# A change to a kernel

A Trainium2 kernel in raw Bass. Each change is traced through the code before it is run; then its result is given, and at the end why.

## The inputs

From the reference program:

~~~python
kernel_name = 'mk_vit_tower_cls_d1_tok_img512_r4_650008'
~~~

The reference program's inputs, by name, type and shape:

~~~text
x: float32 [64, 3, 224, 224]
cls_tok: float32 [1, 1, 128]
L0_tok_W_main: float32 [64, 768]
L0_tok_b_main: float32 [64]
L0_tok_W_sx: float32 [16, 768]
L0_tok_b_sx: float32 [16]
L0_tok_W_sy: float32 [16, 768]
L0_tok_b_sy: float32 [16]
L0_tok_ln_g: float32 [128]
L0_tok_ln_b: float32 [128]
L0_attn_w_qkv: float32 [384, 128]
L0_attn_w_proj: float32 [128, 128]
L0_attn_b_proj: float32 [128]
L0_ffn_router_w: float32 [64, 128]
L0_ffn_bias: float32 [64]
L0_ffn_shared_w_gate: float32 [2, 64, 128]
L0_ffn_shared_w_up: float32 [2, 64, 128]
L0_ffn_shared_w_down: float32 [2, 128, 64]
L0_ffn_w_gate: float32 [64, 64, 128]
L0_ffn_w_up: float32 [64, 64, 128]
L0_ffn_w_down: float32 [64, 128, 64]
~~~

## The kernel

This version passes the check below. Parts that the changes do not touch are left out, as marked.

~~~python
from contextlib import ExitStack
import concourse.bass as bass
from concourse import mybir
F32 = mybir.dt.float32
F32R = mybir.dt.float32r
BF16 = mybir.dt.bfloat16
ALU = mybir.AluOpType
ACT = mybir.ActivationFunctionType
AX_X = mybir.AxisListType.X
D = 128
HEADS, HD = 8, 16
PS, HP = 16, 8
GRID = 14
NTOK = 1 + GRID * GRID
PAIR = 2 * NTOK
COLS = PAIR + 2
T = 99
START = [0, T, NTOK, NTOK + T]
WIDTH = [T, NTOK - T, T, NTOK - T]
EXPERTS, TOPK, F = 64, 6, 64
ROUTED = EXPERTS // 2
UNITS = ROUTED + 1
EPS = 1e-5
GATE_EPS = 1e-9
LOWEST = -104.0
FILLER = -1e30
CHOSEN = 1.0
CREDITS_Y = 2
ROUTE_STEPS = 13
CONV_AT = {22: 1, 23: 2, 25: 1, 26: 2, 27: 1, 28: 1}
def vit_layer(nc, x, conv_w, conv_b, masks, perm, ident, cls_tok, ln_g, ln_b, w_qk, w_v, w_p, b_proj,
              w_r, b_r, w_gate, w_up, w_down, select, before, out):
    B = x.shape[0]
    PAIRS = B // 2
    CAPACITY = float(max(1, int(B * NTOK * TOPK * 2.0 / EXPERTS)))
    with ExitStack() as ctx:
        def sb(name, shape, dt=F32):
            return ctx.enter_context(nc.sbuf_tensor(name, shape, dt))
        def sem(name):
            return ctx.enter_context(nc.semaphore(name))
        def sems(name, n):
            return [sem(f"{name}{i}") for i in range(n)]
        gate_ps = ctx.enter_context(nc.psum_tensor("gate_ps", [128, 512], F32))
        up_ps = ctx.enter_context(nc.psum_tensor("up_ps", [128, 512], F32))
        share_ps = ctx.enter_context(nc.psum_tensor("share_ps", [128, 512], F32))
        y_ps = ctx.enter_context(nc.psum_tensor("y_ps", [128, 512], F32))
        A = ctx.enter_context(nc.psum_tensor("A", [128, 4, 512], F32))
        SCORES = A[0:T, 0:2, 0:PAIR].rearrange("p a (h k) -> p a h k", h=2)
# ... lines 49 to 67 left out
        up_lo = sb("up_lo", [128, UNITS, 128], F32R)
        down_sb = sb("down_sb", [128, UNITS, 128])
        stage = down_sb[:].rearrange("p u m -> p (u m)")
        select_sb = sb("select_sb", [128, ROUTED, 128], F32R)
        image = sb("image", [96, 2 * GRID, GRID * PS])
        raw = sb("raw", [128, COLS])
        pad_y = sb("pad_y", [128, 2, 16, 16])
        pad_x = sb("pad_x", [128, 2, 16, 16])
        bn = sb("bn", [T, 3, 4, 6])
        mv = sb("mv", [T, 3, 4, 2])
# ... lines 78 to 80 left out
        xn = sb("xn", [T, 4, 128])
        xT1 = sb("xT1", [128, COLS])
        q_sb = sb("q_sb", [128, 2, COLS])
        k_sb = sb("k_sb", [128, 2, 4, PAIR])
        v_sb = sb("v_sb", [T, 4, HEADS, 32])
        negmax = sb("negmax", [T, 8, 4])
        sums = sb("sums", [T, 4, HEADS])
# ... lines 88 to 90 left out
        prob = sb("prob", [T, 4, NTOK + 1])
        probT = sb("probT", [T, 2, 2, 4, T])
        heads = sb("heads", [128, 2, COLS])
# ... lines 94 to 96 left out
        xT2 = sb("xT2", [128, COLS])
# ... lines 98 to 108 left out
        slot = logit
        kept = marked[:, :, 0:EXPERTS]
        counts = sb("counts", [T, EXPERTS])
        share_tok = sb("share_tok", [T, 4, 128], F32R)
        share_sb = sb("share_sb", [128, PAIR], F32R)
        x_hi = sb("x_hi", [128, PAIR], F32R)
        x_lo = sb("x_lo", [128, PAIR], F32R)
        tanh = sb("tanh", [128, 2, PAIR])
        hidden = sb("hidden", [128, 3, PAIR])
# ... lines 118 to 120 left out
        stage_in = sem("stage_in")
        split_step = sem("split_step")
        presets = sem("presets")
        image_in = sem("image_in")
        conv_done = sem("conv_done")
        conv_read = sem("conv_read")
# ... lines 127 to 132 left out
        rstd_ready = sems("rstd_ready", 3)
# ... lines 134 to 137 left out
        h0_biased = sem("h0_biased")
# ... lines 139 to 142 left out
        qk_ready = sems("qk_ready", 4)
# ... lines 144 to 148 left out
        pt_done = [sems("pt_done_a", 8), sems("pt_done_b", 8)]
        pt_ready = [sems("pt_ready_a", 8), sems("pt_ready_b", 8)]
        pv_done = sems("pv_done", 8)
        pv_read = sems("pv_read", 8)
# ... lines 153 to 168 left out
        share_hi = sem("share_hi")
        share_tok_ready = sem("share_tok_ready")
# ... lines 171 to 176 left out
        up_done = sem("up_done")
        share_done = sem("share_done")
        tanh_done = sem("tanh_done")
        silu_done = sem("silu_done")
        gated_done = sem("gated_done")
        hidden_done = sem("hidden_done")
        y_done = sem("y_done")
        y_read = sem("y_read")
# ... lines 185 to 188 left out
        NCONST = 17
        x_view = x.rearrange("(p b) c (t y) x -> p c y b t x", b=2, y=PS)
        out_view = out.rearrange("(p b) t d -> p t b d", b=2)
        IMAGE = 12 * 16
        STORED = 2 * 16
        def combo(c):
            return c // 4, c // 2 % 2, c % 2
        def hold(eng, sem_, value):
            eng.wait_ge(sem_, value)
            eng.nop(nofuse=True)
        block = ctx.enter_context(nc.Block())
        @block.sync
        def _(sp):
            for dst, src in ((conv_sb[:], conv_w.rearrange("p (a b) -> p a b", a=HP)),
                             (conv_bias[:], conv_b), (mask_sb[:], masks), (perm_sb[:], perm),
                             (id_sb[:], ident), (cls_sb[:], cls_tok),
                             (wqk_sb[:], w_qk.rearrange("p (a b) -> p a b", a=4)), (wv_sb[:], w_v),
                             (wp_sb[:], w_p.rearrange("p (a b) -> p a b", a=2)), (wr_sb[:], w_r),
                             (before_f, before.rearrange("p (a b) -> p a b", a=2))):
                sp.dma_start(dst, src).then_inc(consts_in, 16)
            def load_image(p):
                for g in range(2):
                    w = GRID * PS - HP * g
                    for c in range(3):
                        for b in range(2):
                            sp.dma_start(image[48 * g + 16 * c:48 * g + 16 * c + 16, GRID * b:GRID * (b + 1), 0:w],
                                         x_view[p, c, :, b, :, HP * g:HP * g + w]).then_inc(image_in, 16)
            load_image(0)
            for dst, src in ((lng_sb, ln_g), (lnb_sb, ln_b), (bproj_sb, b_proj), (brout_sb, b_r)):
                sp.dma_start(dst[:], src).then_inc(consts_in, 16)
            sp.dma_start(stage, w_gate).then_inc(stage_in, 16)
            sp.wait_ge(split_step, 2)
            sp.dma_start(stage, w_up).then_inc(stage_in, 16)
            sp.wait_ge(split_step, 4)
            sp.dma_start(stage[:, 0:ROUTED * 128], select).then_inc(stage_in, 16)
            sp.wait_ge(split_step, 5)
            sp.dma_start(stage, w_down).then_inc(weights_in, 16)
            sp.wait_ge(conv_done, 1)
            load_image(1)
            def store(p):
                sp.wait_ge(out_added, p + 1 + CREDITS_Y)
                for half in range(2):
                    w = WIDTH[half]
                    sp.dma_start(out_view[p, T * half:T * half + w],
                                 out_sb[0:w].rearrange("t (b h) d -> t h b d", h=2)[:, half]
                                 ).then_inc(out_stored, 16)
                sp.wait_ge(out_stored, STORED * (p + 1))
                sp.sem_inc(out_free, 1)
            with sp.Fori(0, PAIRS - 2) as p:
                sp.wait_ge(conv_done, p + 2)
                load_image(p + 2)
                store(p)
            store(PAIRS - 2)
            store(PAIRS - 1)
        @block.tensor
        def _(pe):
            mm, tr = nc.tensor.matmul, nc.tensor.transpose
            ident_t = id_sb[0:T, 0:T]
            def conv(lo, hi):
                for px in range(lo, hi):
                    last = mm(A[:, 0, 0:2 * GRID * GRID].rearrange("p (t x) -> p t x", x=GRID),
                              conv_sb[:, px, :],
                              image[:].rearrange("p t (x q) -> p t x q", q=PS)[:, :, :, px],
                              start=(px == 0), stop=(px == HP - 1))
                return last
            def tokens_to_features(dst, src):
                for j in range(4):
                    w = WIDTH[j]
                    last = tr(dst[:, START[j]:START[j] + w], src[0:w, j, :], id_sb[0:w, 0:w])
                return last
            def scores(c):
                b, g, half = combo(c)
                j = 2 * b + half
                for r in range(4):
                    last = mm(SCORES[:, r // 2, r % 2], q_sb[:, g, START[j]:START[j] + T],
                              k_sb[:, g, r, NTOK * b:NTOK * (b + 1)], start=True, stop=True)
                last.then_inc(scores_done[c], 1)
            def transpose_probs(c, kt):
                for r in range(4):
                    last = tr(A[0:T, 2, T * r:T * (r + 1)], prob[:, r, T * kt:T * kt + T], ident_t)
                last.then_inc(pt_done[kt][c], 1)
            def weigh_values(c):
                b, g, half = combo(c)
                for r in range(4):
                    for kt in range(2):
                        w = WIDTH[kt]
                        last = mm(A[32 * r:32 * r + 32, 3, 0:T],
                                  v_sb[0:w, 2 * b + kt, 4 * g + r, :], probT[0:w, c % 2, kt, r, :],
                                  start=(kt == 0), stop=(kt == 1), tile_position=(0, 32 * r))
                last.then_inc(pv_done[c], 1)
            def conv_part(u, pixels):
                if u in CONV_AT:
                    lo = sum(n for at, n in CONV_AT.items() if at < u)
                    if lo == 0:
                        pe.wait_ge(image_in, pixels)
                    last = conv(lo, lo + CONV_AT[u])
                    if lo + CONV_AT[u] == HP:
                        last.then_inc(conv_done, 1)
            def attention(u, v):
                if u == 1:
                    pe.wait_ge(raw_ready, v)
                    for j in range(4):
                        last = tr(A[0:T, 1, 128 * j:128 * j + 128], raw[:, START[j]:START[j] + T], perm_sb[:])
                    last.then_inc(raw_t, 1)
                if u == 6:
# ... lines 294 to 296 left out
                if u in (7, 8):
                    if u == 7:
                        pe.wait_ge(xT1_ready, v)
                    for n in (2 * (u - 7), 2 * (u - 7) + 1):
                        mm(A[:, (3 + n) % 4, 0:PAIR], wqk_sb[:, n, :], xT1[:, 0:PAIR],
                           start=True, stop=True).then_inc(qk_done[n], 1)
                if u == 9:
                    pe.wait_ge(qk_ready[0], v)
                    for j in range(4):
                        last = mm(A[0:T, 3, 128 * j:128 * j + 128], xT1[:, START[j]:START[j] + T], wv_sb[:],
                                  start=True, stop=True)
                    last.then_inc(v_done, 1)
                if 11 <= u < 19:
                    c = u - 11
                    pe.wait_ge(exp_done[c], v)
                    if c:
                        pe.wait_ge(pt_ready[1][c - 1], v)
                    transpose_probs(c, 0)
                if 10 <= u < 18:
                    if u == 10:
                        for n in range(4):
                            pe.wait_ge(qk_ready[n], v)
                        pe.wait_ge(v_ready, v)
                    scores(u - 10)
                if 11 <= u < 19:
                    c = u - 11
                    pe.wait_ge(pt_ready[0][c], v)
                    transpose_probs(c, 1)
                if 12 <= u < 20:
                    c = u - 12
                    if c == 7:
                        pe.wait_ge(pt_ready[1][c], v)
                    if c:
                        pe.wait_ge(pv_read[c - 1], v)
                    weigh_values(c)
                if u == 20:
                    pe.wait_ge(rwide_ready, v)
                    for g in range(2):
# ... lines 335 to 360 left out
                if u == UNITS:
                    pe.wait_ge(share_tok_ready, v)
                    tokens_to_features(A[:, 3, :], share_tok[:].bitcast(F32)).then_inc(share_t, 1)
            def expert_in(i, n1, v):
                if i == 0:
                    pe.wait_ge(x_lo_ready, v)
                pe.wait_ge(silu_done, n1)
                for w, xs, s, e in ((gate_hi, x_lo, True, False), (gate_lo, x_hi, False, False),
                                    (gate_hi, x_hi, False, True)):
                    last = mm(gate_ps[:, 0:PAIR], w[:, i, :], xs[:], start=s, stop=e)
                last.then_inc(gate_done, 1)
                pe.wait_ge(gated_done, n1)
                for w, xs, s, e in ((up_hi, x_lo, True, False), (up_lo, x_hi, False, False),
                                    (up_hi, x_hi, False, True)):
                    last = mm(up_ps[:, 0:PAIR], w[:, i, :], xs[:], start=s, stop=e)
                last.then_inc(up_done, 1)
            def spread_share(i, n1, v):
                if i == 0:
                    pe.wait_ge(share_sb_ready, v)
                pe.wait_ge(hidden_done, n1)
                if i < ROUTED:
                    mm(share_ps[:, 0:PAIR], select_sb[:, i, :], share_sb[:], start=True, stop=True
                       ).then_inc(share_done, 1)
                else:
                    pe.nop().then_inc(share_done, 1)
            def expert_out(i):
                last = mm(y_ps[:, 0:PAIR], down_sb[:, i, :], hidden[:, i % 3, :],
                          start=(i == 0), stop=(i == UNITS - 1))
                if i == UNITS - 1:
                    last.then_inc(y_done, 1)
            def experts_and_attention(v, base, v_next, pixels):
                for i in range(UNITS):
                    expert_in(i, base + (i + 1), v)
                    if i >= 2:
                        expert_out(i - 2)
                    spread_share(i, base + (i + 1), v)
                    if v_next is not None:
                        attention(i, v_next)
                    if pixels is not None:
                        conv_part(i, pixels)
                expert_out(UNITS - 2)
                if v_next is not None:
                    attention(UNITS, v_next)
                pe.wait_ge(hidden_done, base + (UNITS + 1))
                expert_out(UNITS - 1)
                pe.wait_ge(y_read, v)
                for j in range(4):
                    last = tr(A[0:T, 2, 128 * j:128 * j + 128], y_sb[:, START[j]:START[j] + T], id_sb[:])
                last.then_inc(y_t, 1)
            pe.wait_ge(consts_in, 16 * 15)
            pe.wait_ge(presets, 5)
            pe.wait_ge(image_in, IMAGE)
            conv(0, HP).then_inc(conv_done, 1)
            for u in range(UNITS):
                attention(u, 1)
                conv_part(u, 2 * IMAGE)
            attention(UNITS, 1)
            pe.wait_ge(weights_in, 16)
            pe.wait_ge(split_step, 5)
            with pe.Fori(0, PAIRS - 2) as p:
                experts_and_attention(pe.snap(p + 1), pe.snap(p * UNITS), pe.snap(p + 2), IMAGE * (p + 3))
            experts_and_attention(PAIRS - 1, (PAIRS - 2) * UNITS, PAIRS, None)
            experts_and_attention(PAIRS, (PAIRS - 1) * UNITS, None, None)
        @block.scalar
        def _(act):
            go = nc.scalar.activation
            def patches(part, v):
                bank = A[:, 0, 0:2 * GRID * GRID]
                if part == 0:
                    act.wait_ge(conv_done, v)
                if part < 2:
                    pad = (pad_y, pad_x)[part]
                    for to, of in ((64, 96), (96, 64)):
                        go(pad[to:to + 32, :, 1:1 + GRID, 1:1 + GRID],
                           bank[of:of + 32].rearrange("p (b t x) -> p b t x", b=2, x=GRID), ACT.Copy,
                           scale=mask_sb[of:of + 32, part:part + 1])
                else:
                    go(raw[:, 0:PAIR].rearrange("p (b n) -> p b n", b=2)[:, :, 1:NTOK],
                       bank.rearrange("p (b n) -> p b n", b=2), ACT.Identity, bias=conv_bias[:, 0:1]
                       ).then_inc(conv_read, 1)
            def attention(u, v, v_conv):
                if u == 6:
                    act.wait_ge(xn1_t, v)
                    go(xT1[:, 0:PAIR], A[:, 2, 0:PAIR], ACT.Copy).then_inc(xT1_ready, 1)
                if u in (7, 8):
                    n = 2 * (u - 7) + 1
                    act.wait_ge(qk_done[n], v)
                    for r in range(4):
                        last = go(k_sb[32 * r:32 * r + 32, n // 2, r, :],
                                  A[32 * r:32 * r + 32, (3 + n) % 4, 0:PAIR], ACT.Copy)
                    last.then_inc(qk_ready[n], 1)
                if u == 9:
                    act.wait_ge(v_done, v)
                    go(v_sb[:, :, :, 0:HD], A[0:T, 3, :].rearrange("p (j h d) -> p j h d", j=4, h=HEADS), ACT.Copy
                       ).then_inc(v_ready, 1)
                if 11 <= u < 19:
                    c = u - 11
                    act.wait_ge(pt_done[0][c], v)
                    go(probT[:, c % 2, 0], A[0:T, 2, 0:4 * T].rearrange("p (r q) -> p r q", r=4), ACT.Copy
                       ).then_inc(pt_ready[0][c], 1)
                if 10 <= u < 18:
                    c = u - 10
                    b, g, half = combo(c)
                    act.wait_ge(max_ready[c], v)
                    if c:
                        act.wait_ge(pt_done[1][c - 1], v)
                    for r in range(4):
                        last = go(prob[:, r, 0:NTOK], SCORES[:, r // 2, r % 2], ACT.Exp,
                                  bias=negmax[:, c, r:r + 1],
                                  accum_out=sums[:, 2 * b + half, 4 * g + r:4 * g + r + 1])
                    last.then_inc(exp_done[c], 1)
                if u == 24:
                    act.wait_ge(xn2_t, v)
                    go(xT2[:, 0:PAIR], A[:, 1, 0:PAIR], ACT.Copy).then_inc(xT2_ready, 1)
                if u == 26:
                    act.wait_ge(shifted_ready, v)
                    go(expl[:], shifted[:, :, 0:EXPERTS], ACT.Exp).then_inc(expl_ready, 1)
                if 29 <= u < 32 and v_conv is not None:
                    patches(u - 29, v_conv)
            def expert(i, n2):
                act.wait_ge(gate_done, n2)
                go(tanh[:, i % 2, :], gate_ps[:, 0:PAIR], ACT.Tanh, scale=0.5).then_inc(tanh_done, 1)
            def hand_over(v, units):
                act.wait_ge(up_done, units)
                act.wait_ge(xT2_ready, v)
                go(x_hi[:], xT2[:, 0:PAIR], ACT.Copy).then_inc(x_hi_ready, 1)
            def take_shares(v):
                act.wait_ge(share_t, v)
                go(share_sb[:], A[:, 3, 0:PAIR], ACT.Copy).then_inc(share_sb_ready, 1)
            def read_y(v):
                act.wait_ge(y_done, v)
                go(y_sb[:, 0:PAIR], y_ps[:, 0:PAIR], ACT.Copy).then_inc(y_read, 1)
            act.wait_ge(consts_in, 16 * 15)
            act.wait_ge(presets, 5)
            act.sem_inc(tanh_done, 1)
            for part in range(3):
# ... lines 497 to 500 left out
            take_shares(1)
            def experts_and_attention(base, v, v_next, v_conv):
                for i in range(UNITS):
                    expert(i, base + (i + 2))
                    attention(i, v_next, v_conv)
                hand_over(v_next, base + (UNITS + 1))
                take_shares(v_next)
                read_y(v)
# ... lines 509 to 515 left out
        def _(dve):
            V = nc.vector
            def statistics(k, src, v):
                for j in range(4):
                    last = V.bn_stats(bn[:, k, j, :], src[:, j, :])
                last.then_inc(bn_done[k], 1)
                hold(dve, bn_done[k], v)
                for j in range(4):
                    last = V.bn_aggr(mv[:, k, j, :], bn[:, k, j, :])
                last.then_inc(var_ready[k], 1)
            def normalise(k, dst, src, v):
                dve.wait_ge(rstd_ready[k], v)
                for j in range(4):
                    last = V.tensor_scalar(dst[:, j, :], src[:, j, :], mv[:, k, j, 0:1], rstd[:, k, j:j + 1],
                                           ALU.subtract, ALU.mult)
                return last
            def attention(u, v, route):
# ... lines 533 to 543 left out
                if u in (7, 8):
                    n = 2 * (u - 7)
                    dve.wait_ge(qk_done[n], v)
                    V.tensor_scalar(q_sb[:, n // 2, 0:PAIR], A[:, (3 + n) % 4, 0:PAIR], HD ** -0.5, None, ALU.mult
                                    ).then_inc(qk_ready[n], 1)
                if 10 <= u < 18:
                    c = u - 10
                    dve.wait_ge(scores_done[c], v)
                    V.tensor_reduce(negmax[:, c, :].rearrange("p (a h) -> p a h", a=2), SCORES, AX_X, ALU.max,
                                    negate=True).then_inc(max_ready[c], 1)
                if 11 <= u < 19:
                    c = u - 11
                    dve.wait_ge(pt_done[1][c], v)
                    V.tensor_copy(probT[:, c % 2, 1], A[0:T, 2, 0:4 * T].rearrange("p (r q) -> p r q", r=4)
                                  ).then_inc(pt_ready[1][c], 1)
                if 12 <= u < 20:
                    c = u - 12
                    b, g, half = combo(c)
                    j = 2 * b + half
                    dve.wait_ge(pv_done[c], v)
                    V.tensor_copy(heads[:, g, START[j]:START[j] + WIDTH[j]], A[:, 3, 0:WIDTH[j]]
                                  ).then_inc(pv_read[c], 1)
                if u == 18:
                    dve.wait_ge(exp_done[7], v)
                    V.reciprocal(rinv[:], sums[:]).then_inc(rinv_done, 1)
# ... lines 569 to 576 left out
                if u == 20:
                    dve.wait_ge(rwide_t, v)
                    dve.wait_ge(pv_read[7], v)
                    for g in range(2):
                        last = V.tensor_tensor(heads[:, g, 0:PAIR], heads[:, g, 0:PAIR], A[:, g, 0:PAIR], ALU.mult)
                    last.then_inc(heads_ready, 1)
                if u == 21:
                    dve.wait_ge(proj_done, v)
                    dve.wait_ge(h0_biased, v)
                    dve.wait_ge(resid_copied, v)
                    V.tensor_tensor(h1[:].rearrange("p j d -> p (j d)"), A[0:T, 2, :],
# ... lines 588 to 593 left out
                if u == 25:
# ... lines 595 to 601 left out
                    V.tensor_tensor(logit[:], logit[:], lmax[:].unsqueeze(2).to_broadcast([T, 4, EXPERTS]),
                                    ALU.subtract).then_inc(route_step, 1)
                    dve.wait_ge(route_step, route + 3)
                    V.tensor_scalar(shifted[:, :, 0:EXPERTS], logit[:], LOWEST, None, ALU.max
# ... lines 606 to 634 left out
                if u == 29:
# ... lines 636 to 644 left out
                    dve.wait_ge(rden_ready, v)
                    V.tensor_tensor(slot[:], kept, rden[:].unsqueeze(2).to_broadcast([T, 4, EXPERTS]), ALU.mult
                                    ).then_inc(route_step, 1)
                if u == 30:
                    dve.wait_ge(route_step, route + 13)
                    V.tensor_copy(share_tok[:, :, 0:EXPERTS], slot[:]).then_inc(share_hi, 1)
                    dve.wait_ge(share_hi, v)
                    V.tensor_tensor(share_tok[:, :, EXPERTS:], slot[:], share_tok[:, :, 0:EXPERTS].bitcast(F32),
                                    ALU.subtract).then_inc(share_tok_ready, 1)
            def expert(i, n2):
                h = hidden[:, i % 3, :]
                dve.wait_ge(tanh_done, n2)
                V.scalar_tensor_tensor(h, tanh[:, i % 2, :], 1.0, gate_ps[:, 0:PAIR], ALU.add, ALU.mult
                                       ).then_inc(silu_done, 1)
                dve.wait_ge(silu_done, n2)
                dve.wait_ge(up_done, n2)
                V.tensor_tensor(h, h, up_ps[:, 0:PAIR], ALU.mult).then_inc(gated_done, 1)
                dve.wait_ge(gated_done, n2)
                if i < ROUTED:
                    dve.wait_ge(share_done, n2)
                    V.tensor_tensor(h, h, share_ps[:, 0:PAIR], ALU.mult).then_inc(hidden_done, 1)
                else:
                    V.tensor_scalar(h, h, 0.25, None, ALU.mult).then_inc(hidden_done, 1)
            def add_output(v):
                dve.wait_ge(y_t, v)
                dve.wait_ge(resid_copied, v + 1)
                dve.wait_ge(out_free, v + 1)
                V.tensor_tensor(out_sb[:].rearrange("p j d -> p (j d)"), A[0:T, 2, :],
                                resid[:].rearrange("p j d -> p (j d)"), ALU.add).then_inc(out_added, 1)
            for t in (raw[:], pad_y[:], pad_x[:], xT1[:], q_sb[:], k_sb[:], v_sb[:], prob[:], heads[:], xT2[:], counts[:]):
                V.memset(t, 0.0)
            V.memset(topr[:], FILLER)
            V.memset(shifted[:], FILLER)
# ... lines 678 to 690 left out
            for n, (hi, lo) in enumerate(((gate_hi, gate_lo), (up_hi, up_lo))):
                flat = hi[:].rearrange("p u m -> p (u m)")
                dve.wait_ge(stage_in, 16 * (n + 1))
                V.tensor_copy(flat, stage).then_inc(split_step, 1)
                dve.wait_ge(split_step, 2 * n + 1)
                V.tensor_tensor(lo[:].rearrange("p u m -> p (u m)"), stage, flat.bitcast(F32), ALU.subtract
                                ).then_inc(split_step, 1)
            dve.wait_ge(stage_in, 48)
            V.tensor_copy(select_sb[:].rearrange("p u m -> p (u m)"), stage[:, 0:ROUTED * 128]).then_inc(split_step, 1)
            for u in range(UNITS):
                attention(u, 1, 0)
            def experts_and_attention(base, v, v_next, route):
                for i in range(UNITS):
                    expert(i, base + (i + 2))
                    attention(i, v_next, route)
                add_output(v)
# ... lines 707 to 714 left out
        def _(pool):
            G = nc.gpsimd
            def root(k, v):
                hold(pool, var_ready[k], v)
                G.tensor_scalar(var_eps[:, k, :], mv[:, k, :, 1], EPS, None, ALU.add).then_inc(eps_added[k], 1)
                pool.wait_ge(eps_added[k], v)
                G.tensor_tensor(rstd[:, k, :], var_eps[:, k, :], half_neg[:], ALU.pow).then_inc(rstd_ready[k], 1)
            def neighbours(v):
                pool.wait_ge(conv_read, v)
                for pad, sem_, places in ((pad_y, raw_step, ((64, 2, 1), (96, 0, 1))),
                                          (pad_x, raw_ready, ((64, 1, 2), (96, 1, 0)))):
                    for at, dy, dx in places:
                        dst = raw[at:at + 32, 0:PAIR].rearrange("p (b n) -> p b n", b=2)[:, :, 1:NTOK].rearrange(
                            "p b (t x) -> p b t x", x=GRID)
                        last = G.tensor_tensor(dst, dst, pad[at:at + 32, :, dy:dy + GRID, dx:dx + GRID], ALU.add)
                    last.then_inc(sem_, 1)
                    pool.wait_ge(sem_, v)
            def attention(u, v, v_conv):
                if u == 1:
                    root(0, v)
                if u == 2:
                    pool.wait_ge(z_ready, v)
                    G.tensor_tensor(xn[:], xn[:], lng_sb[:].unsqueeze(1).to_broadcast([T, 4, 128]), ALU.mult
                                    ).then_inc(scaled, 1)
                    pool.wait_ge(scaled, v)
                    G.tensor_tensor(h0[:], xn[:], lnb_sb[:].unsqueeze(1).to_broadcast([T, 4, 128]), ALU.add).then_inc(shifted_h0, 1)
                    hold(pool, shifted_h0, v)
                    G.tensor_copy(h0[0:1, 2, :], cls_sb[:])
                    G.tensor_copy(h0[0:1, 0, :], cls_sb[:]).then_inc(h0_ready, 1)
                if u == 4:
                    root(1, v)
                if u == 5:
                    pool.wait_ge(xn1_ready, v)
                    G.tensor_tensor(h0[:], h0[:], bproj_sb[:].unsqueeze(1).to_broadcast([T, 4, 128]), ALU.add).then_inc(h0_biased, 1)
                if u == 22:
                    root(2, v)
                if u == 31 and v_conv is not None:
                    pool.wait_ge(rstd_ready[2], v)
                    neighbours(v_conv)
            def hand_over(v):
                pool.wait_ge(x_hi_ready, v)
                G.tensor_tensor(x_lo[:], xT2[:, 0:PAIR], x_hi[:].bitcast(F32), ALU.subtract).then_inc(x_lo_ready, 1)
                pool.wait_ge(h1_ready, v)
                hold(pool, out_added, v + 1)
                G.tensor_copy(resid[:], h1[:]).then_inc(resid_copied, 1)
            pool.wait_ge(consts_in, 16 * 15)
            pool.wait_ge(presets, 5)
            neighbours(1)
            for u in range(UNITS):
                attention(u, 1, 2)
            hand_over(1)
            with pool.Fori(0, PAIRS - 2) as p:
                v_next, v_conv = pool.snap(p + 2), pool.snap(p + 3)
                for i in range(UNITS):
                    attention(i, v_next, v_conv)
                hand_over(v_next)
            for i in range(UNITS):
                attention(i, PAIRS, None)
            hand_over(PAIRS)
def kernel(**inputs):
    import numpy as np
    import concourse.bacc as bacc
    from concourse.bass_utils import run_bass_kernel_spmd as run
    a = {k: np.asarray(v) for k, v in inputs.items()}
    f4 = np.float32
    P = PS
    main = a["L0_tok_W_main"].reshape(64, 3, P, 2, HP).transpose(3, 1, 2, 4, 0)
    sy = a["L0_tok_W_sy"].reshape(16, 3, P, 2, HP).transpose(3, 1, 2, 4, 0)
    sx = a["L0_tok_W_sx"].reshape(16, 3, P, 2, HP).transpose(3, 1, 2, 4, 0)
    conv = np.zeros((2, 3, P, HP, 128), f4)
    conv[..., 0:64] = main
    conv[:, :, HP:, :, 64:80] = sy[:, :, :HP]
    conv[1, ..., 80:96] = sx[0]
    conv[:, :, :HP, :, 96:112] = sy[:, :, HP:]
    conv[0, ..., 112:128] = sx[1]
    bm, bx, by = a["L0_tok_b_main"], a["L0_tok_b_sx"], a["L0_tok_b_sy"]
    conv_b = np.concatenate([bm, by, bx, by, bx]).reshape(128, 1)
    masks = np.zeros((4, 2, 16, 2), f4)
    masks[:, 0, :, 0] = 1
    masks[:, 1, :, 1] = 1
    perm = np.zeros((128, 128), f4)
    order = np.concatenate([np.arange(64), np.arange(96, 112), np.arange(64, 80), np.arange(112, 128),
                            np.arange(80, 96)])
    perm[np.arange(128), order] = 1
    qkv = a["L0_attn_w_qkv"].reshape(3, 2, 4, HD, D)
    w_qk = np.zeros((D, 2, 2, 4, 32), f4)
    w_qk[..., 0:HD] = qkv[0:2].transpose(4, 1, 0, 2, 3)
    w_p = np.zeros((2, 4, 32, D), f4)
    w_p[:, :, 0:HD, :] = a["L0_attn_w_proj"].T.reshape(2, 4, HD, D)
    def by_feature(routed, shared):
        return np.concatenate([routed.reshape(-1, D), shared.reshape(-1, D)]).T
    down = np.concatenate([a["L0_ffn_w_down"], a["L0_ffn_shared_w_down"]]).transpose(0, 2, 1)
    select = np.zeros((2, EXPERTS, EXPERTS, F), f4)
    select[:, np.arange(EXPERTS), np.arange(EXPERTS), :] = 0.5
    before = np.ones((T, 2, T), f4)
    before[:, 0, :] = np.triu(np.ones((T, T), f4), 1)
    arrays = {
        "x": a["x"], "conv_w": conv.reshape(96, HP * 128), "conv_b": conv_b, "masks": masks.reshape(128, 2),
        "perm": perm, "ident": np.eye(128, dtype=f4), "cls_tok": a["cls_tok"].reshape(1, D),
        "ln_g": np.broadcast_to(a["L0_tok_ln_g"], (T, D)), "ln_b": np.broadcast_to(a["L0_tok_ln_b"], (T, D)),
        "w_qk": w_qk.reshape(D, 512), "w_v": qkv[2].reshape(D, D).T,
        "w_p": w_p.reshape(2, 128, D).transpose(1, 0, 2).reshape(128, 256),
        "b_proj": np.broadcast_to(a["L0_attn_b_proj"], (T, D)),
        "w_r": a["L0_ffn_router_w"].T, "b_r": np.broadcast_to(a["L0_ffn_bias"], (T, EXPERTS)),
        "w_gate": by_feature(a["L0_ffn_w_gate"], a["L0_ffn_shared_w_gate"]),
        "w_up": by_feature(a["L0_ffn_w_up"], a["L0_ffn_shared_w_up"]),
        "w_down": down.reshape(UNITS, 128, D).transpose(1, 0, 2).reshape(128, UNITS * D),
        "select": select.reshape(128, EXPERTS * F), "before": before.reshape(T, 2 * T),
    }
    arrays = {k: np.ascontiguousarray(v) for k, v in arrays.items()}
    nc = bacc.Bacc("TRN2", target_bir_lowering=False, num_devices=1)
    args = [nc.dram_tensor(f"in_{k}", v.shape, mybir.dt.from_np(v.dtype), kind="ExternalInput").ap()
            for k, v in arrays.items()]
    shape = (a["x"].shape[0], NTOK, D)
    args.append(nc.dram_tensor("out_0", shape, F32, kind="ExternalOutput").ap())
    vit_layer(nc, **dict(zip(list(arrays) + ["out"], args)))
    r = run(nc, [{f"in_{k}": v for k, v in arrays.items()}], core_ids=[0])
    return r.results[0]["out_0"]
~~~

## The check

Each version is built for the chip and then run in the instruction-level simulator with its race detector on. The run must end, and the outputs must be finite and agree with the reference within bounds. A version can fail by a data race, a semaphore race, a deadlock, NaN or inf, wrong values, a read of memory that it has not written, or a refusal by the build. The simulator fills memory that was never written with NaN and refuses most reads of bytes that still belong to an earlier tile.

## Change 1, to the kernel above

~~~diff
--- before.py
+++ after.py
@@ -27,7 +27,8 @@
 CHOSEN = 1.0
 CREDITS_Y = 2
 ROUTE_STEPS = 13
-CONV_AT = {22: 1, 23: 2, 25: 1, 26: 2, 27: 1, 28: 1}
+CONV_AT = {1: 2, 2: 2, 3: 2, 4: 2}
+BY_POOL = [24, 25, 26, 27, 28, 29, 30, 31]
 def vit_layer(nc, x, conv_w, conv_b, masks, perm, ident, cls_tok, ln_g, ln_b, w_qk, w_v, w_p, b_proj,
               w_r, b_r, w_gate, w_up, w_down, select, before, out):
     B = x.shape[0]
@@ -68,7 +69,7 @@
         up_lo = sb("up_lo", [128, UNITS, 128], F32R)
         down_sb = sb("down_sb", [128, UNITS, 128])
         stage = down_sb[:].rearrange("p u m -> p (u m)")
-        select_sb = sb("select_sb", [128, ROUTED, 128], F32R)
+        select_sb = sb("select_sb", [128, EXPERTS], F32R)
         image = sb("image", [96, 2 * GRID, GRID * PS])
         raw = sb("raw", [128, COLS])
         pad_y = sb("pad_y", [128, 2, 16, 16])
@@ -81,7 +82,7 @@
         xn = sb("xn", [T, 4, 128])
         xT1 = sb("xT1", [128, COLS])
         q_sb = sb("q_sb", [128, 2, COLS])
-        k_sb = sb("k_sb", [128, 2, 4, PAIR])
+        k_sb = sb("k_sb", [128, 2, PAIR])
         v_sb = sb("v_sb", [T, 4, HEADS, 32])
         negmax = sb("negmax", [T, 8, 4])
         sums = sb("sums", [T, 4, HEADS])
@@ -177,6 +178,7 @@
         up_done = sem("up_done")
         share_done = sem("share_done")
         tanh_done = sem("tanh_done")
+        share_copied = sem("share_copied")
         silu_done = sem("silu_done")
         gated_done = sem("gated_done")
         hidden_done = sem("hidden_done")
@@ -220,11 +222,12 @@
             sp.wait_ge(split_step, 2)
             sp.dma_start(stage, w_up).then_inc(stage_in, 16)
             sp.wait_ge(split_step, 4)
-            sp.dma_start(stage[:, 0:ROUTED * 128], select).then_inc(stage_in, 16)
+            sp.dma_start(stage[:, 0:EXPERTS], select).then_inc(stage_in, 16)
             sp.wait_ge(split_step, 5)
             sp.dma_start(stage, w_down).then_inc(weights_in, 16)
-            sp.wait_ge(conv_done, 1)
-            load_image(1)
+            for p in (1, 2):
+                sp.wait_ge(conv_done, p)
+                load_image(p)
             def store(p):
                 sp.wait_ge(out_added, p + 1 + CREDITS_Y)
                 for half in range(2):
@@ -234,12 +237,12 @@
                                  ).then_inc(out_stored, 16)
                 sp.wait_ge(out_stored, STORED * (p + 1))
                 sp.sem_inc(out_free, 1)
-            with sp.Fori(0, PAIRS - 2) as p:
-                sp.wait_ge(conv_done, p + 2)
-                load_image(p + 2)
+            with sp.Fori(0, PAIRS - 3) as p:
+                sp.wait_ge(conv_done, p + 3)
+                load_image(p + 3)
                 store(p)
-            store(PAIRS - 2)
-            store(PAIRS - 1)
+            for p in range(PAIRS - 3, PAIRS):
+                store(p)
         @block.tensor
         def _(pe):
             mm, tr = nc.tensor.matmul, nc.tensor.transpose
@@ -260,8 +263,10 @@
                 b, g, half = combo(c)
                 j = 2 * b + half
                 for r in range(4):
-                    last = mm(SCORES[:, r // 2, r % 2], q_sb[:, g, START[j]:START[j] + T],
-                              k_sb[:, g, r, NTOK * b:NTOK * (b + 1)], start=True, stop=True)
+                    at = slice(32 * r, 32 * r + 32)
+                    last = mm(SCORES[:, r // 2, r % 2], q_sb[at, g, START[j]:START[j] + T],
+                              k_sb[at, g, NTOK * b:NTOK * (b + 1)], start=True, stop=True,
+                              tile_position=(32 * r, 0))
                 last.then_inc(scores_done[c], 1)
             def transpose_probs(c, kt):
                 for r in range(4):
@@ -284,7 +289,7 @@
                     last = conv(lo, lo + CONV_AT[u])
                     if lo + CONV_AT[u] == HP:
                         last.then_inc(conv_done, 1)
-            def attention(u, v):
+            def attention(u, v, v_conv=None):
                 if u == 1:
                     pe.wait_ge(raw_ready, v)
                     for j in range(4):
@@ -297,6 +302,8 @@
                 if u in (7, 8):
                     if u == 7:
                         pe.wait_ge(xT1_ready, v)
+                        if v_conv is not None:
+                            pe.wait_ge(conv_read, v_conv)
                     for n in (2 * (u - 7), 2 * (u - 7) + 1):
                         mm(A[:, (3 + n) % 4, 0:PAIR], wqk_sb[:, n, :], xT1[:, 0:PAIR],
                            start=True, stop=True).then_inc(qk_done[n], 1)
@@ -306,11 +313,15 @@
                         last = mm(A[0:T, 3, 128 * j:128 * j + 128], xT1[:, START[j]:START[j] + T], wv_sb[:],
                                   start=True, stop=True)
                     last.then_inc(v_done, 1)
+                if 12 <= u < 20:
+                    c = u - 12
+                    pe.wait_ge(pt_ready[1][c], v)
+                    if c:
+                        pe.wait_ge(pv_read[c - 1], v)
+                    weigh_values(c)
                 if 11 <= u < 19:
                     c = u - 11
                     pe.wait_ge(exp_done[c], v)
-                    if c:
-                        pe.wait_ge(pt_ready[1][c - 1], v)
                     transpose_probs(c, 0)
                 if 10 <= u < 18:
                     if u == 10:
@@ -322,13 +333,6 @@
                     c = u - 11
                     pe.wait_ge(pt_ready[0][c], v)
                     transpose_probs(c, 1)
-                if 12 <= u < 20:
-                    c = u - 12
-                    if c == 7:
-                        pe.wait_ge(pt_ready[1][c], v)
-                    if c:
-                        pe.wait_ge(pv_read[c - 1], v)
-                    weigh_values(c)
                 if u == 20:
                     pe.wait_ge(rwide_ready, v)
                     for g in range(2):
@@ -379,7 +383,8 @@
                     pe.wait_ge(share_sb_ready, v)
                 pe.wait_ge(hidden_done, n1)
                 if i < ROUTED:
-                    mm(share_ps[:, 0:PAIR], select_sb[:, i, :], share_sb[:], start=True, stop=True
+                    mm(share_ps[:, 0:PAIR], select_sb[:, 2 * i:2 * i + 2].unsqueeze(2).to_broadcast([128, 2, F]),
+                       share_sb[:], start=True, stop=True
                        ).then_inc(share_done, 1)
                 else:
                     pe.nop().then_inc(share_done, 1)
@@ -388,14 +393,14 @@
                           start=(i == 0), stop=(i == UNITS - 1))
                 if i == UNITS - 1:
                     last.then_inc(y_done, 1)
-            def experts_and_attention(v, base, v_next, pixels):
+            def experts_and_attention(v, base, v_next, v_conv, pixels):
                 for i in range(UNITS):
                     expert_in(i, base + (i + 1), v)
                     if i >= 2:
                         expert_out(i - 2)
                     spread_share(i, base + (i + 1), v)
                     if v_next is not None:
-                        attention(i, v_next)
+                        attention(i, v_next, v_conv)
                     if pixels is not None:
                         conv_part(i, pixels)
                 expert_out(UNITS - 2)
@@ -412,15 +417,16 @@
             pe.wait_ge(image_in, IMAGE)
             conv(0, HP).then_inc(conv_done, 1)
             for u in range(UNITS):
-                attention(u, 1)
+                attention(u, 1, 2)
                 conv_part(u, 2 * IMAGE)
             attention(UNITS, 1)
             pe.wait_ge(weights_in, 16)
             pe.wait_ge(split_step, 5)
             with pe.Fori(0, PAIRS - 2) as p:
-                experts_and_attention(pe.snap(p + 1), pe.snap(p * UNITS), pe.snap(p + 2), IMAGE * (p + 3))
-            experts_and_attention(PAIRS - 1, (PAIRS - 2) * UNITS, PAIRS, None)
-            experts_and_attention(PAIRS, (PAIRS - 1) * UNITS, None, None)
+                experts_and_attention(pe.snap(p + 1), pe.snap(p * UNITS), pe.snap(p + 2), pe.snap(p + 3),
+                                      IMAGE * (p + 3))
+            experts_and_attention(PAIRS - 1, (PAIRS - 2) * UNITS, PAIRS, None, None)
+            experts_and_attention(PAIRS, (PAIRS - 1) * UNITS, None, None, None)
         @block.scalar
         def _(act):
             go = nc.scalar.activation
@@ -445,21 +451,13 @@
                 if u in (7, 8):
                     n = 2 * (u - 7) + 1
                     act.wait_ge(qk_done[n], v)
-                    for r in range(4):
-                        last = go(k_sb[32 * r:32 * r + 32, n // 2, r, :],
-                                  A[32 * r:32 * r + 32, (3 + n) % 4, 0:PAIR], ACT.Copy)
-                    last.then_inc(qk_ready[n], 1)
+                    go(k_sb[:, n // 2, :], A[:, (3 + n) % 4, 0:PAIR], ACT.Copy).then_inc(qk_ready[n], 1)
                 if u == 9:
                     act.wait_ge(v_done, v)
                     go(v_sb[:, :, :, 0:HD], A[0:T, 3, :].rearrange("p (j h d) -> p j h d", j=4, h=HEADS), ACT.Copy
                        ).then_inc(v_ready, 1)
                 if 11 <= u < 19:
                     c = u - 11
-                    act.wait_ge(pt_done[0][c], v)
-                    go(probT[:, c % 2, 0], A[0:T, 2, 0:4 * T].rearrange("p (r q) -> p r q", r=4), ACT.Copy
-                       ).then_inc(pt_ready[0][c], 1)
-                if 10 <= u < 18:
-                    c = u - 10
                     b, g, half = combo(c)
                     act.wait_ge(max_ready[c], v)
                     if c:
@@ -469,17 +467,25 @@
                                   bias=negmax[:, c, r:r + 1],
                                   accum_out=sums[:, 2 * b + half, 4 * g + r:4 * g + r + 1])
                     last.then_inc(exp_done[c], 1)
+                    act.wait_ge(pt_done[0][c], v)
+                    go(probT[:, c % 2, 0], A[0:T, 2, 0:4 * T].rearrange("p (r q) -> p r q", r=4), ACT.Copy
+                       ).then_inc(pt_ready[0][c], 1)
                 if u == 24:
                     act.wait_ge(xn2_t, v)
                     go(xT2[:, 0:PAIR], A[:, 1, 0:PAIR], ACT.Copy).then_inc(xT2_ready, 1)
                 if u == 26:
                     act.wait_ge(shifted_ready, v)
                     go(expl[:], shifted[:, :, 0:EXPERTS], ACT.Exp).then_inc(expl_ready, 1)
-                if 29 <= u < 32 and v_conv is not None:
-                    patches(u - 29, v_conv)
+                if u == 5 and v_conv is not None:
+                    for part in range(3):
+                        patches(part, v_conv)
             def expert(i, n2):
                 act.wait_ge(gate_done, n2)
                 go(tanh[:, i % 2, :], gate_ps[:, 0:PAIR], ACT.Tanh, scale=0.5).then_inc(tanh_done, 1)
+                if i in BY_POOL:
+                    act.wait_ge(silu_done, n2)
+                    act.wait_ge(share_done, n2)
+                    go(tanh[:, i % 2, :], share_ps[:, 0:PAIR], ACT.Copy).then_inc(share_copied, 1)
             def hand_over(v, units):
                 act.wait_ge(up_done, units)
                 act.wait_ge(xT2_ready, v)
@@ -546,6 +552,13 @@
                     dve.wait_ge(qk_done[n], v)
                     V.tensor_scalar(q_sb[:, n // 2, 0:PAIR], A[:, (3 + n) % 4, 0:PAIR], HD ** -0.5, None, ALU.mult
                                     ).then_inc(qk_ready[n], 1)
+                if 12 <= u < 20:
+                    c = u - 12
+                    b, g, half = combo(c)
+                    j = 2 * b + half
+                    dve.wait_ge(pv_done[c], v)
+                    V.tensor_copy(heads[:, g, START[j]:START[j] + WIDTH[j]], A[:, 3, 0:WIDTH[j]]
+                                  ).then_inc(pv_read[c], 1)
                 if 10 <= u < 18:
                     c = u - 10
                     dve.wait_ge(scores_done[c], v)
@@ -556,13 +569,6 @@
                     dve.wait_ge(pt_done[1][c], v)
                     V.tensor_copy(probT[:, c % 2, 1], A[0:T, 2, 0:4 * T].rearrange("p (r q) -> p r q", r=4)
                                   ).then_inc(pt_ready[1][c], 1)
-                if 12 <= u < 20:
-                    c = u - 12
-                    b, g, half = combo(c)
-                    j = 2 * b + half
-                    dve.wait_ge(pv_done[c], v)
-                    V.tensor_copy(heads[:, g, START[j]:START[j] + WIDTH[j]], A[:, 3, 0:WIDTH[j]]
-                                  ).then_inc(pv_read[c], 1)
                 if u == 18:
                     dve.wait_ge(exp_done[7], v)
                     V.reciprocal(rinv[:], sums[:]).then_inc(rinv_done, 1)
@@ -659,6 +665,8 @@
                 dve.wait_ge(silu_done, n2)
                 dve.wait_ge(up_done, n2)
                 V.tensor_tensor(h, h, up_ps[:, 0:PAIR], ALU.mult).then_inc(gated_done, 1)
+                if i in BY_POOL:
+                    return
                 dve.wait_ge(gated_done, n2)
                 if i < ROUTED:
                     dve.wait_ge(share_done, n2)
@@ -671,7 +679,7 @@
                 dve.wait_ge(out_free, v + 1)
                 V.tensor_tensor(out_sb[:].rearrange("p j d -> p (j d)"), A[0:T, 2, :],
                                 resid[:].rearrange("p j d -> p (j d)"), ALU.add).then_inc(out_added, 1)
-            for t in (raw[:], pad_y[:], pad_x[:], xT1[:], q_sb[:], k_sb[:], v_sb[:], prob[:], heads[:], xT2[:], counts[:]):
+            for t in (raw[:], pad_y[:], pad_x[:], xT1[:], q_sb[:], v_sb[:], prob[:], heads[:], xT2[:], counts[:]):
                 V.memset(t, 0.0)
             V.memset(topr[:], FILLER)
             V.memset(shifted[:], FILLER)
@@ -696,7 +704,7 @@
                 V.tensor_tensor(lo[:].rearrange("p u m -> p (u m)"), stage, flat.bitcast(F32), ALU.subtract
                                 ).then_inc(split_step, 1)
             dve.wait_ge(stage_in, 48)
-            V.tensor_copy(select_sb[:].rearrange("p u m -> p (u m)"), stage[:, 0:ROUTED * 128]).then_inc(split_step, 1)
+            V.tensor_copy(select_sb[:], stage[:, 0:EXPERTS]).then_inc(split_step, 1)
             for u in range(UNITS):
                 attention(u, 1, 0)
             def experts_and_attention(base, v, v_next, route):
@@ -748,9 +756,15 @@
                     G.tensor_tensor(h0[:], h0[:], bproj_sb[:].unsqueeze(1).to_broadcast([T, 4, 128]), ALU.add).then_inc(h0_biased, 1)
                 if u == 22:
                     root(2, v)
-                if u == 31 and v_conv is not None:
-                    pool.wait_ge(rstd_ready[2], v)
+                if u == 6 and v_conv is not None:
+                    pool.wait_ge(h0_biased, v)
                     neighbours(v_conv)
+            def expert(i, n2, copies):
+                if i in BY_POOL:
+                    pool.wait_ge(gated_done, n2)
+                    pool.wait_ge(share_copied, copies + (BY_POOL.index(i) + 1))
+                    G.tensor_tensor(hidden[:, i % 3, :], hidden[:, i % 3, :], tanh[:, i % 2, :], ALU.mult
+                                    ).then_inc(hidden_done, 1)
             def hand_over(v):
                 pool.wait_ge(x_hi_ready, v)
                 G.tensor_tensor(x_lo[:], xT2[:, 0:PAIR], x_hi[:].bitcast(F32), ALU.subtract).then_inc(x_lo_ready, 1)
@@ -763,14 +777,17 @@
             for u in range(UNITS):
                 attention(u, 1, 2)
             hand_over(1)
-            with pool.Fori(0, PAIRS - 2) as p:
-                v_next, v_conv = pool.snap(p + 2), pool.snap(p + 3)
+            def experts_and_attention(base, copies, v_next, v_conv):
                 for i in range(UNITS):
+                    expert(i, base + (i + 2), copies)
                     attention(i, v_next, v_conv)
                 hand_over(v_next)
+            with pool.Fori(0, PAIRS - 2) as p:
+                experts_and_attention(pool.snap(p * UNITS), pool.snap(p * len(BY_POOL)),
+                                      pool.snap(p + 2), pool.snap(p + 3))
+            experts_and_attention((PAIRS - 2) * UNITS, (PAIRS - 2) * len(BY_POOL), PAIRS, None)
             for i in range(UNITS):
-                attention(i, PAIRS, None)
-            hand_over(PAIRS)
+                expert(i, (PAIRS - 1) * UNITS + i + 2, (PAIRS - 1) * len(BY_POOL))
 def kernel(**inputs):
     import numpy as np
     import concourse.bacc as bacc
@@ -804,8 +821,7 @@
     def by_feature(routed, shared):
         return np.concatenate([routed.reshape(-1, D), shared.reshape(-1, D)]).T
     down = np.concatenate([a["L0_ffn_w_down"], a["L0_ffn_shared_w_down"]]).transpose(0, 2, 1)
-    select = np.zeros((2, EXPERTS, EXPERTS, F), f4)
-    select[:, np.arange(EXPERTS), np.arange(EXPERTS), :] = 0.5
+    select = np.concatenate([np.eye(EXPERTS, dtype=f4)] * 2) / 2
     before = np.ones((T, 2, T), f4)
     before[:, 0, :] = np.triu(np.ones((T, T), f4), 1)
     arrays = {
@@ -819,7 +835,7 @@
         "w_gate": by_feature(a["L0_ffn_w_gate"], a["L0_ffn_shared_w_gate"]),
         "w_up": by_feature(a["L0_ffn_w_up"], a["L0_ffn_shared_w_up"]),
         "w_down": down.reshape(UNITS, 128, D).transpose(1, 0, 2).reshape(128, UNITS * D),
-        "select": select.reshape(128, EXPERTS * F), "before": before.reshape(T, 2 * T),
+        "select": select, "before": before.reshape(T, 2 * T),
     }
     arrays = {k: np.ascontiguousarray(v) for k, v in arrays.items()}
     nc = bacc.Bacc("TRN2", target_bir_lowering=False, num_devices=1)
~~~

### Trace

1. The hunks in order.
 - Constants: `CONV_AT` moves the convolution to u=1..4 (A bank 0). `BY_POOL` is units 24..31.
 - `select_sb` shrinks to [128, 64] and `k_sb` to [128, 2, PAIR]; `share_copied` is new.
 - SP: a short `select` load, images 1 and 2 loaded up front, loop shortened to PAIRS-3.
 - PE `scores`: 32-partition slices with `tile_position=(32 * r, 0)`, A banks 0 and 1.
 - PE attention: `conv_read` wait at u=7; `weigh_values` moved ahead of the transposes.
 - PE `spread_share`: broadcast stationary operand. `v_conv` is threaded through the callers.
 - ACT: one `k_sb` copy; exp and the kt=0 copy share c=u-11; patches move to u=5; share copy into `tanh` for BY_POOL.
 - DVE: `heads` copy earlier; early return in `expert`; `k_sb` memset dropped.
 - Pool: neighbours at u=6; new `expert` incrementing `hidden_done`; loops rewritten.
 - Host: `select` becomes two halved identities.

2. Images. SP waits `conv_done` 1 and 2, loading images 1 and 2, then in trip p waits p+3 and loads p+3. PE's prologue waits 2*IMAGE (images 0, 1). Trip 0 waits 3*IMAGE, which image 2 supplies after the prologue's convolution raises `conv_done` to 2. The last trip, p=PAIRS-3, needs PAIRS images; SP's last trip loads index PAIRS-1. The counts agree, and `store` covers 0..PAIRS-1.

3. Can the moved convolution lose bank 0? ACT runs `patches` at u=5 after `conv_done`; PE's projection n=1 takes bank (3+1)%4=0 at u=7 after `conv_read` v_conv. Part 2 carries that increment, and ACT is strict FIFO by the Trainium skill. `raw` is rewritten only after `conv_done`, which PE raises after its u=1 transposes of `raw`. Pool had already passed `raw_ready` for the older pads. The printed uses close; other early uses of bank 0 in left-out lines cannot be judged.

4. `k_sb` without memset: the ACT copy writes all 128 partitions and 394 columns in each g. `scores` reads 0..196 or 197..393. Features 16..31 of each head block are zeros from `w_qk`. `q_sb` at j=3 reads through column 394, still memset. Every byte has a writer.

5. Attention pipeline, u=11: PE issues transpose(0,0) after `exp_done[0]`, then scores(1), then transpose(0,1) after `pt_ready[0][0]`. ACT runs exp 0, then waits `pt_done[0][0]`. At u=12 PE weighs 0 after `pt_ready[1][0]`, which also frees bank 2 for transpose(1,0). A middle trip, u=15, weighs 3 after `pv_read[2]`. At u=19 weigh 7 waits `pt_ready[1][7]` from u=18. DVE takes pv(u-12), max(u-10), pt(u-11), in PE's order. Its u=18 wait on `exp_done[7]` is served by ACT at u=18, which needs `max_ready[7]` from u=17. No cycle.

6. Row tiles. r=0 and r=1 write disjoint columns of bank 0, r=2 and r=3 of bank 1, with no semaphore between. Is that legal? The Trainium skill's PSUM page says different row tiles may not access one bank at the same time and that the measured case raises a collision on silicon. These writes share quadrants, so this is a genuine hazard for the chip. All four sit on one PE queue, whose matmuls start and complete in order, and the written columns are disjoint. Whether the simulator's detector reports a row-tile overlap is not shown, so this stays open as a rival.

7. Selection. `select_sb[:, 2 * i:2 * i + 2].unsqueeze(2).to_broadcast([128, 2, F])` gives 128 columns: m picks expert 2i + m//64, adding hi (partitions 0..63) and lo (64..127), times 0.5. This equals the old matrix. `V.tensor_copy` writes the F32R tile before `split_step` reaches 5, which PE awaits.

8. BY_POOL buffers, unit 24. ACT waits `silu_done` before overwriting `tanh[:, 0, :]`, so DVE has read it, and `share_done` before reading the share bank. Pool touches only SBUF. `share_copied` starts at 0 and Pool waits copies+1 for unit 24, copies+8 for unit 31. ACT rewrites tanh slot 0 for unit 26 after `gate_done`, issued by PE after spread_share(25) waited for unit 24's `hidden_done`. DVE writing `hidden` slot i%3 follows the gate issued after expert_out(i-3). These close.

9. `hidden_done` now has two incrementing engines. At the handover 23→24, DVE finishes unit 23 before `gated_done` of unit 24, which Pool awaits, so the order holds. At 31→32 the question is whether DVE's increment for unit 32 must follow Pool's for unit 31.
 - DVE unit 32 waits `tanh_done`, `silu_done`, `up_done`, `gated_done`; with i = ROUTED it takes the else branch, skipping `share_done`, then increments `hidden_done`.
 - `tanh_done` comes from gate(32). PE issues that after spread_share(31), whose wait covers unit 30 only. Up(32) needs `gated_done` of unit 31, a DVE increment.
 - ACT copies unit 31's share before tanh 32, but Pool's multiply after `share_copied` is awaited by none of these.

10. Numbers, base 0, with the one-step offset that the waits imply: after unit 30 `hidden_done` is 32. spread_share(32) waits 33, meaning unit 31. Either Pool's unit 31 or DVE's unit 32 can supply 33. If DVE is first, PE proceeds to `expert_out(UNITS - 2)` reading `hidden[:, 1, :]` while Pool may still be writing it. In the last pair there is no attention to PE, so no hidden attention line can order them there. Pool's single multiply may well win in time, yet no wait enforces it.

11. Deadlock at the new waits: ACT unit i needs share(i), PE needs hidden(i-1), Pool needs the copy of i-1 already issued. The chain descends and ends at unit 23.

12. Weighing. The ambiguous count of `hidden_done` at 31→32 follows from printed waits and arises in every pair; a happens-before detector sees it whichever engine is faster. The row-tile bank sharing occurs earlier, but its detection is uncertain because one queue orders the writes. The forecast is a semaphore race, with a bank conflict as the rival.

Verdict before the run: it fails with a semaphore race (chance of passing: 9 in 100).

### Result

The version was refused by the build.

~~~text
AssertionError: matmul: the stationary operand (lhsT) lowers to [[64, 128], [1, 2], [0, 64]], which must be a [K, M] pattern with exactly one free dimension (got 3 dims including the partition dim); slice or rearrange lhsT so its free dims merge (the compiler back end: "RHS AP can only have one free dimension")
  line 246, in vit_layer: @block.tensor
  line 426, in _: experts_and_attention(pe.snap(p + 1), pe.snap(p * UNITS), pe.snap(p + 2), pe.snap(p + 3),
  line 401, in experts_and_attention: spread_share(i, base + (i + 1), v)
  line 386, in spread_share: mm(share_ps[:, 0:PAIR], select_sb[:, 2 * i:2 * i + 2].unsqueeze(2).to_broadcast([128, 2, F]),
~~~

## Trying a fix

The message refuses the `lhsT` of `spread_share`. A slice of two columns of `select_sb`, made [128, 2, F] by `to_broadcast`, lowers to [[64, 128], [1, 2], [0, 64]]: row pitch 64, two experts at step 1, 64 repeats at step 0. Steps 1 and 0 cannot merge, but one free dimension is demanded. Step 7 checked only the values. The column shrink and that broadcast set it off. A repair must supply 128 contiguous columns per unit. Expanding in the DVE copy keeps the short load and small host array; only the tile regains its width. Steps 9 and 10 also hold: unit 32's `hidden_done` increment by DVE is unordered against Pool's for unit 31. Waiting for `share_done` in unit 32 too puts it after PE's wait.

~~~diff
--- before.py
+++ after.py
@@ -70,5 +70,5 @@
         down_sb = sb("down_sb", [128, UNITS, 128])
         stage = down_sb[:].rearrange("p u m -> p (u m)")
-        select_sb = sb("select_sb", [128, EXPERTS], F32R)
+        select_sb = sb("select_sb", [128, ROUTED, 128], F32R)
         image = sb("image", [96, 2 * GRID, GRID * PS])
         raw = sb("raw", [128, COLS])
@@ -384,6 +384,5 @@
                 pe.wait_ge(hidden_done, n1)
                 if i < ROUTED:
-                    mm(share_ps[:, 0:PAIR], select_sb[:, 2 * i:2 * i + 2].unsqueeze(2).to_broadcast([128, 2, F]),
-                       share_sb[:], start=True, stop=True
+                    mm(share_ps[:, 0:PAIR], select_sb[:, i, :], share_sb[:], start=True, stop=True
                        ).then_inc(share_done, 1)
                 else:
@@ -669,6 +668,6 @@
                     return
                 dve.wait_ge(gated_done, n2)
+                dve.wait_ge(share_done, n2)
                 if i < ROUTED:
-                    dve.wait_ge(share_done, n2)
                     V.tensor_tensor(h, h, share_ps[:, 0:PAIR], ALU.mult).then_inc(hidden_done, 1)
                 else:
@@ -705,5 +704,6 @@
                                 ).then_inc(split_step, 1)
             dve.wait_ge(stage_in, 48)
-            V.tensor_copy(select_sb[:], stage[:, 0:EXPERTS]).then_inc(split_step, 1)
+            V.tensor_copy(select_sb[:].rearrange("p u (e f) -> p (u e) f", f=F),
+                          stage[:, 0:EXPERTS].unsqueeze(2).to_broadcast([128, EXPERTS, F])).then_inc(split_step, 1)
             for u in range(UNITS):
                 attention(u, 1, 0)
~~~

Each unit again reads 128 adjacent columns, with the old values, and the tile returns to its passing size while `k_sb` stays smaller, so space should suffice. PE's nop raises `share_done` for unit 32 only after the wait for unit 31, so no count changes and no cycle appears. Risks left are a detector that objects to row tiles of `scores` sharing banks 0 and 1, and left-out uses of bank 0 meeting the moved convolution. Chance of passing: 72 in 100.

The patched version failed with a data race.

~~~text
PsumBankConflict: PSUM bank conflict (core 0): PE WRITE(A) and the earlier PE WRITE(A) both use PSUM bank 4, partitions 0-31, and nothing orders them: the earlier instruction is PE instruction #33 and engine PE is only synchronized with PE instructions through #32. PSUM collision: two Tensor Engine matmuls from different row tiles (stationary operands at SBUF partitions 0 and 32, tiling mode 32x128) write the same PSUM bank quadrant (partitions 0-98 and 0-98) without ordering. The PE array runs different row tiles of one tiling mode concurrently; on trn2 this is NRT error 1004 (PSUM_COLLISION) at 4 or more fp32 columns per matmul and silently wrong sums at 1-2 columns. Order the two with a semaphore wait, or put them on different banks. (neuron-cc's scheduler fences such pairs, in a pass concourse does not run; Tile serializes the accesses to each PSUM bank.)
[cut]
~~~

### A second try, on top of the first

The build no longer refuses the stationary operand; the fault that it hid now shows. The run stops too early to test the `share_done` order. Four PSUM tensors fill banks 0 to 3, so bank 4 is A's bank 0. In `scores`, the slices `at` of the operands put r=0 and r=1 in the row tiles at partitions 0 and 32. Both write partitions 0-98 (T = 99) there with no wait between; r=2 and r=3 share A's bank 1 likewise. Queue order does not order row tiles, as step 6 feared. Issuing 0 and 2, then a completion wait, then 1 and 3 separates them and keeps the small `k_sb`. No semaphore may be added, so `scores_done[c]` rises twice per v. Between combos, `exp_done` already orders them. The message is cut.

~~~diff
--- before.py
+++ after.py
@@ -260,8 +260,11 @@
                     last = tr(dst[:, START[j]:START[j] + w], src[0:w, j, :], id_sb[0:w, 0:w])
                 return last
-            def scores(c):
+            def scores(c, v):
                 b, g, half = combo(c)
                 j = 2 * b + half
-                for r in range(4):
+                for r in (0, 2, 1, 3):
+                    if r == 1:
+                        last.then_inc(scores_done[c], 1)
+                        pe.wait_ge(scores_done[c], v * 2 - 1)
                     at = slice(32 * r, 32 * r + 32)
                     last = mm(SCORES[:, r // 2, r % 2], q_sb[at, g, START[j]:START[j] + T],
@@ -329,5 +332,5 @@
                             pe.wait_ge(qk_ready[n], v)
                         pe.wait_ge(v_ready, v)
-                    scores(u - 10)
+                    scores(u - 10, v)
                 if 11 <= u < 19:
                     c = u - 11
@@ -561,5 +564,5 @@
                 if 10 <= u < 18:
                     c = u - 10
-                    dve.wait_ge(scores_done[c], v)
+                    dve.wait_ge(scores_done[c], v * 2)
                     V.tensor_reduce(negmax[:, c, :].rearrange("p (a h) -> p a h", a=2), SCORES, AX_X, ALU.max,
                                     negate=True).then_inc(max_ready[c], 1)
~~~

The wait on r=2 also covers the earlier r=0, since matmuls complete in order, so r=1 and r=3 find both banks released. PE waits for 2v-1 and DVE for 2v; the second increment comes after PE's wait, so neither count is ambiguous. No semaphore is added. Risks are the doubled expressions inside the loops, another `scores_done` user in left-out lines, and a fault behind this early stop, such as bank 0 under the moved convolution. Chance of passing: 76 in 100.

The patched version passed the check.

The pass bears out both repairs and shows that the doubled `scores_done` counts hold. No run tested the `share_done` line alone, and the patched version was not run on a chip. It cures the faults, giving up the overlap of neighbouring row tiles and the narrow `select_sb`. "Step 7 checked only the values" is false: it checked the writer too. "128 contiguous columns" is one way: one free dim suffices. "No semaphore may be added" guesses at left-out declarations.

## Why change 1 failed

The message gives the rule that stops the build: a stationary operand has one free dim. Free dims of more than one element merge only when the outer step equals the inner step times its count; here 0 × 64 = 0, against 1. The old stored run of 128 elements met this.

The second run gives another rule, which the Trainium skill's PSUM page supports: matmuls of different row tiles of one tiling mode may not write one bank quadrant unordered. Before the change, `scores` used all 128 rows and had no such tiles.

On a chip. The build refuses this version, so no program exists and nothing reaches a chip.

The trace in hindsight. Step 7 went wrong. It found that the operand "gives 128 columns" and "equals the old matrix", then closed on values and on the writer of the F32R tile. It assumed that any view with 128 columns may be stationary, and never wrote out its steps and counts.

Step 6 named the row-tile hazard but left its detection open, since one queue orders the writes. The second run settled it: the detector reports the pair. The verdict had ranked it below the semaphore race.

Steps 9 and 10 named that race on `hidden_done`. The recount of 33 agrees, but no run reported it: the first version never ran, and `dve.wait_ge(share_done, n2)` covered unit 32 from the first patch on. PE's `pe.nop()` increment follows the wait for 33, which then only Pool's unit 31 can supply.

To carry over. When a matmul's stationary operand becomes a new view, broadcast or not, write its [step, count] pairs and check that the stationary operand's free dims merge into one, as well as checking its values. When matmuls are split into row tiles, check that no two unordered ones of different row tiles of one tiling mode write the same PSUM bank quadrant.
